# A change to a kernel

A Trainium2 kernel in raw Bass. Each change is traced through the code before it is run; then its result is given, and at the end why.

## The inputs

The reference program's inputs, by name, type and shape:

~~~text
x: float32 [3125, 256]
src: int32 [53125]
dst: int32 [53125]
L0_gnn_w: float32 [1]
L0_gnn_W1: float32 [64, 256]
L0_gnn_W2: float32 [32, 64]
L0_gnn_W3: float32 [256, 32]
L0_mix_Wq: float32 [256, 256]
L0_mix_Wkv: float32 [512, 256]
L0_mix_Wproj: float32 [256, 256]
L0_mix_bproj: float32 [256]
L0_ffn_router_w: float32 [8, 256]
L0_ffn_w1: float32 [8, 256, 256]
L0_ffn_b1: float32 [8, 256]
L0_ffn_w2: float32 [8, 256, 256]
L0_ffn_b2: float32 [8, 256]
~~~

## The kernel

This version passes the check below. Parts that the changes do not touch are left out, as marked.

~~~python
from contextlib import ExitStack
import concourse.bass as bass
import concourse.mybir as mybir
from concourse.alu_op_type import AluOpType as ALU
F32, F16, BF16 = mybir.dt.float32, mybir.dt.float16, mybir.dt.bfloat16
F32R = mybir.dt.float32r
I32, U32 = mybir.dt.int32, mybir.dt.uint32
ACT = mybir.ActivationFunctionType
AX_X = mybir.AxisListType.X
N, D = 3125, 256
NE = 53125
TP = 125
NT = N // TP
J = 5
G = NT // J
EC = NE // TP
P = 128
H1, H2 = 64, 32
NX = 8
HD = 32
NH = D // HD
EPS = 1e-5
MAGIC = 12582912.0
CA, CB = 3 * TP, 2 * TP
SPAN = [(0, CA), (CA, CA + CB)]
WR = J * TP + 1
SPAN_R = [(0, 314), (314, WR)]
W = 5
NG = N // W
NB = NG // TP
GT = TP // W
CODE = 16384
KW = 126
BLOCKS = [(0, 4), (4, 8), (8, 12), (12, 16), (16, 20), (20, 24), (24, 25)]
NBLK = len(BLOCKS)
TURNS = [(0, 7), (7, 13), (13, 19), (19, 25)]
NTURN = len(TURNS)
HALF_TILES = 12
CTX0 = 128
assert NG == NB * TP and GT * W == TP and NE % TP == 0
def build(nc, a, out):
    ztab = nc.dram_tensor("ztab", (N, 3 * H1), BF16, kind="Internal").ap()
    codes = nc.dram_tensor("codes", (NE, 1), F32, kind="Internal").ap()
    with ExitStack() as ctx:
        def sb(name, shape, dt=F32):
            return ctx.enter_context(nc.sbuf_tensor(name, shape, dt))
        def sem(name):
            return ctx.enter_context(nc.semaphore(name))
        bank = [ctx.enter_context(nc.psum_tensor(f"bank{i}", [P, 512], F32)) for i in range(8)]
        agg = bank[0:3]
        lg_ps = bank[3]
        m0, m1, h0, h1 = bank[4:8]
        y0, y1, spare = bank[0:3]
        chunk_ps = (m0, m1)
        turn_ps = (h0, h1)
        mix_ps = h1
        hbank = (m0, m1, h0)
        c0, c1 = h1, lg_ps
        yslot = [b[0:TP, 0:D] for b in (y0, y1)]
        by_token = [c0[0:TP, 0:D], c0[0:TP, D:2 * D], c1[0:TP, 0:D], c1[0:TP, D:2 * D], c0[0:TP, 0:D]]
        class Region:
            def __init__(self, name, words, rounded=False):
                with nc.sbuf_tensor(name, [P, words], F32) as first:
                    self.t, self.at, self.words = first, 0, words
                self.rounded = sb(name + "_r", [P, words], F32R)
            def restart(self):
                self.at = 0
                return self
            def take_rounded(self, rows, n):
                self.at += n
                assert self.at <= self.words
                return self.rounded[0:rows, self.at - n:self.at]
            def take(self, rows, n, dt=F32):
                words = n if dt in (F32, I32) else (n + 1) // 2
                v = self.t[0:rows, self.at:self.at + words]
                self.at += words
                assert self.at <= self.words
                return v if dt == F32 else v.bitcast(dt)[:, 0:n]
        xb = sb("xb", [TP, NT, D])
        r = Region("region_z", NT * H1 + NT * 3 * H1 // 2)
        z = r.take(TP, NT * H1).rearrange("p (t h) -> p t h", t=NT)
# ... lines 82 to 84 left out
        r = Region("region_q", NT * 2 * TP)
        qp_all = r.take(P, NT * 2 * TP).rearrange("p (t n) -> p t n", t=NT)
        r.restart()
        hT = r.take(P, 4 * J * TP).rearrange("p (s f n) -> p s f n", s=2, f=2)
        r = Region("region_a", GT * (KW + P) + NT * P + N + 1)
        koh = r.take(P, 2 * GT * KW, BF16).rearrange("p (s c n) -> p s c n", s=2, c=GT)
        loh = r.take(P, 2 * GT * P, BF16).rearrange("p (s c n) -> p s c n", s=2, c=GT)
        adj = r.take(P, 2 * NT * P, BF16).rearrange("p (s t n) -> p s t n", s=2, t=NT)
        adjT = r.take(P, 2 * N, BF16).rearrange("p (s n) -> p s n", s=2)
        r.restart()
        h1T = r.take(P, (HALF_TILES + 1) * TP)
        x2 = r.take(TP, J * D).rearrange("p (j d) -> p j d", j=J)
        tk = r.take(TP, J * D).rearrange("p (j d) -> p j d", j=J)
        acc = r.take(TP, J * D).rearrange("p (j d) -> p j d", j=J)
        t_hi = r.take_rounded(P, 2 * WR).rearrange("p (k n) -> p k n", k=2)
        t_lo = r.take_rounded(P, 2 * WR).rearrange("p (k n) -> p k n", k=2)
        combT = r.take(NX, J * TP)
        lgT = r.take(NX, J * TP)
        wide = r.take(TP, 2 * J * D).rearrange("p (s j d) -> p s j d", s=2, j=J)
        r.restart()
        spill_rows = r.take(TP, 3 * H1, BF16).rearrange("p (s h) -> p s h", s=3)
        spill_l = r.take(TP, TP, BF16)
        spill_t = r.take(TP, NT + 1, BF16)[:, 0:NT]
        spill_dst = r.take(TP, 1, I32)
        spill_rhs = r.take(TP, N + 1, BF16)[:, 0:N]
        r = Region("region_w1", NX * 2 * D)
        src = r.take(TP, EC, I32)
        gid = r.take(TP, EC)
        rnd = r.take(TP, EC)
        code = r.take(TP, EC)
        diag = r.take(TP, TP)
# ... lines 116 to 156 left out
        ident = sb("ident", [P, P])
# ... lines 158 to 177 left out
        start_i = sb("start_i", [TP, NB], I32)
        held = sb("held", [TP, 1])
        unheld = sb("unheld", [P, 1])
        spill = sb("spill", [P, 1], I32)
        keys = sb("keys", [P, NG, 2], BF16)
        locs = sb("locs", [P, NG, 2], BF16)
        zr = sb("zr", [TP, J, H1])
        mout = sb("mout", [P, 2, D])
        mctx = sb("mctx", [P, 2, P])
        ksum = sb("ksum", [P, 2])
        ksum_of = sb("ksum_of", [P, 2, NH])
        den = sb("den", [TP, 2, NT * NH])
        qn = sb("qn", [P, 2, 2 * TP])
        stats2 = sb("stats2", [TP, J, 6])
        mv2 = sb("mv2", [TP, J, 2])
        std2 = sb("std2", [TP, J])
        rstd2 = sb("rstd2", [TP, J])
        shift2 = sb("shift2", [TP, J])
        lg = sb("lg", [TP, J, NX])
        top = sb("top", [TP, J, NX])
        top_at = sb("top_at", [TP, J, NX], U32)
        top_atf = sb("top_atf", [TP, J, NX])
        ex = sb("ex", [TP, J, NX])
        exs = sb("exs", [TP, J])
        pw = sb("pw", [TP, J, 2])
# ... lines 203 to 212 left out
        t1_ready, t1_copied, zq_ready, z_copied, q_read, kv_ready, k_read, v_read = map(sem, (
            "t1_ready", "t1_copied", "zq_ready", "z_copied", "q_read", "kv_ready", "k_read", "v_read"))
        k_done, qp_done, ctx_used, ctx_ready, ctx_masked, mout_ready, mout_done = map(sem, (
            "k_done", "qp_done", "ctx_used", "ctx_ready", "ctx_masked", "mout_ready", "mout_done"))
        zstep, zparts_done, ztab_stored = map(sem, ("zstep", "zparts_done", "ztab_stored"))
# ... lines 218 to 223 left out
        pad_zeroed, wident_done, koh_done, loh_done, chunk_ready, adj_done = map(sem, (
            "pad_zeroed", "wident_done", "koh_done", "loh_done", "chunk_ready", "adj_done"))
        turn_ready, adjT_act, adjT_dve, summed, agg_ready = map(sem, (
            "turn_ready", "adjT_act", "adjT_dve", "summed", "agg_ready"))
        den_ready, den_inv, widened, den_spread, qn_done, mix_ready, mix_added = map(sem, (
            "den_ready", "den_inv", "widened", "den_spread", "qn_done", "mix_ready", "mix_added"))
# ... lines 230 to 240 left out
        def column(tile):
            return (tile % HALF_TILES) * TP if tile < 2 * HALF_TILES else HALF_TILES * TP
        def rows_of(tile):
            half = tile // HALF_TILES if tile < 2 * HALF_TILES else 0
            return half * H1, (half + 1) * H1
        def block_out(i):
            if i == NBLK - 1:
                return lg_ps[0:H1, 0:TP]
            half = i // 3
            return agg[i % 3][half * H1:(half + 1) * H1, 0:4 * TP]
        def turned_tiles(n, w):
            return turn_ps[n % 2][:].bitcast(BF16)[:, 0:w * P].rearrange("p (t n) -> p t n", t=w)
        block = ctx.enter_context(nc.Block())
        @block.sync
        def _(sp):
            sp.sem_inc(stored, 16)
            def load_x(g):
                rows = a["x"].rearrange("(g t p) d -> g p t d", p=TP, g=G)[g]
                sp.dma_start(xb[0:112, g * J:(g + 1) * J, :], rows[0:112]).then_inc(x_in[g], 16)
                sp.dma_start(xb[112:TP, g * J:(g + 1) * J, :], rows[112:TP]).then_inc(x_in[g], 16)
            load_x(0)
            sp.dma_start(src, a["src"].rearrange("(p c) -> p c", p=TP)).then_inc(edges_in, 16)
# ... lines 263 to 266 left out
            for g in range(1, G):
                load_x(g)
            sp.dma_start(wself[:], a["w"].rearrange("(a b) -> a b", a=1).to_broadcast([TP, 1])).then_inc(gnn_in, 16)
            sp.dma_start(w2g[0:H1, :], a["W2T"]).then_inc(gnn_in, 16)
            sp.dma_start(w2g[H1:2 * H1, :], a["W2T"]).then_inc(gnn_in, 16)
            sp.dma_start(w3g[:], a["W3T"]).then_inc(gnn_in, 16)
            sp.dma_start(bp[:], a["bp"].rearrange("(a d) -> a d", a=1).to_broadcast([TP, D])).then_inc(mix_in, 16)
            sp.dma_start(wp[:], a["WpT"].rearrange("(k p) h -> p k h", p=P)).then_inc(mix_in, 16)
            sp.wait_ge(codes_done, 1)
# ... lines 276 to 294 left out
        def _(pool):
            nc.gpsimd.memset(epsc[:], EPS).then_inc(eps_set, 1)
            nc.gpsimd.memset(ident[:], 0.0).then_inc(pool_step, 1)
            nc.gpsimd.memset(same_head[:], 1.0).then_inc(pool_step, 1)
            nc.gpsimd.memset(ones[:], 1.0)
            nc.gpsimd.memset(zeros[:], 0.0)
            pool.wait_ge(pool_step, 2)
            nc.gpsimd.affine_select(out=ident[:], in_=ident[:], compare_op=ALU.not_equal, fill=1.0, base=0,
                                    pattern=[[-1, P]], channel_multiplier=1).then_inc(pool_set, 1)
# ... lines 304 to 312 left out
            nc.gpsimd.affine_select(out=blocks, in_=blocks, compare_op=ALU.is_ge, fill=0.0, base=0,
                                    pattern=[[-HD, P // HD], [0, HD]], channel_multiplier=1).then_inc(pool_step, 1)
            pool.wait_ge(pool_step, 3)
            nc.gpsimd.affine_select(out=blocks, in_=blocks, compare_op=ALU.is_ge, fill=0.0, base=HD - 1,
                                    pattern=[[HD, P // HD], [0, HD]], channel_multiplier=-1)
            pool.wait_ge(pool_set, 1)
            nc.gpsimd.tensor_copy(ident16[:], ident[:]).then_inc(pool_set, 1)
            for s in range(2):
                last = nc.gpsimd.memset(adj[:, s, :, TP:P], 0.0)
            last.then_inc(pad_zeroed, 1)
            def keep(t):
                pool.wait_ge(xn_done, t + 1)
                nc.gpsimd.tensor_tensor(xb[:, t, :], xb[:, t, :], xn[:, t % 2, :], ALU.add).then_inc(xn_added, 1)
            def split_z(g):
                here = slice(g * J, (g + 1) * J)
                pool.wait_ge(z_copied, (g + 1) * J)
                nc.gpsimd.tensor_copy(zparts[:, here, 0, :], z[:, here, :]).then_inc(zstep, 1)
                pool.wait_ge(zstep, g * 3 + 1)
                nc.gpsimd.tensor_tensor(zr[:], z[:, here, :], zparts[:, here, 0, :], ALU.subtract).then_inc(zstep, 1)
                pool.wait_ge(zstep, g * 3 + 2)
                nc.gpsimd.tensor_copy(zparts[:, here, 1, :], zr[:]).then_inc(zstep, 1)
                pool.wait_ge(zstep, g * 3 + 3)
                nc.gpsimd.tensor_tensor(zparts[:, here, 2, :], zr[:], zparts[:, here, 1, :],
                                        ALU.subtract).then_inc(zparts_done, 1)
            def add_bias(g):
                here = xb[:, g * J:(g + 1) * J, :]
                pool.wait_ge(mix_in, 32)
                pool.wait_ge(xn_added, (g + 1) * J)
                nc.gpsimd.tensor_tensor(here, here, bp[:].rearrange("p (a d) -> p a d", a=1).to_broadcast([TP, J, D]),
                                        ALU.add).then_inc(bp_added, 1)
            for t in range(NT):
                keep(t)
                if t == 3:
                    pool.wait_ge(row_done, 1)
                    for b in range(NB):
                        nc.gpsimd.indirect_dma_start(
                            dst_rows[:, b, :], None, a["dst"].rearrange("(p c) -> p c", p=TP),
                            bass.IndirectOffsetOnAxis(row_i[:, b:b + 1], 0)).then_inc(rows_in[b], 16)
                if t == 6:
                    pool.wait_ge(start_done, 1)
                    pool.wait_ge(codes_stored, 16)
                    for b in range(NB):
                        nc.gpsimd.indirect_dma_start(
                            win[:, b, :], None, codes,
                            bass.IndirectOffsetOnAxis(start_i[:, b:b + 1], 0)).then_inc(wins_landed[b], 16)
                if t % J == J - 1 and t // J >= 1:
                    split_z(t // J - 1)
                    add_bias(t // J - 1)
            split_z(G - 1)
            add_bias(G - 1)
            pool.wait_ge(ztab_stored, 16)
            pool.wait_ge(spill_known, 1)
            with pool.If(pool.value_load(spill[0:1, 0:1], min_val=0, max_val=1) > 0):
                pool.wait_ge(summed, NT)
                pool.sem_inc(spill_summed, 1)
                with pool.Fori(0, EC) as c:
                    pool.wait_ge(spill_summed, c + 1)
                    nc.gpsimd.tensor_copy(spill_dst, dst[:, bass.ds(c, 1)]).then_inc(spill_copied, 1)
                    pool.wait_ge(spill_copied, c + 1)
                    pool.sem_inc(passed, 1)
                    nc.gpsimd.indirect_dma_start(
                        spill_rows.rearrange("p s h -> p (s h)"), None, ztab,
                        bass.IndirectOffsetOnAxis(spill_dst, 0)).then_inc(spill_landed, 16)
                pool.wait_ge(spill_summed, EC + 1)
            for b in range(NB):
                pool.wait_ge(rows_in[b], 16)
                pool.wait_ge(wins_landed[b], 16)
        @block.scalar
        def _(act):
            act.wait_ge(eps_set, 1)
            act.wait_ge(stats_done, 1)
            nc.scalar.activation(std[:, 0:J], mv[:, 0:J, 1], ACT.Sqrt, bias=epsc[:]).then_inc(std_done, 1)
            def copy_transposed(t):
                act.wait_ge(t1_ready, t + 1)
                if t >= 2:
                    act.wait_ge(kv_ready, t - 1)
                nc.scalar.copy(xnT[:, t % 2, :, :], (m0, m1)[t % 2][:, 0:CB].rearrange("p (k n) -> p k n", k=2)
                               ).then_inc(t1_copied, 1)
            def z_q_and_k(t):
                s = t % 2
                act.wait_ge(zq_ready, t + 1)
                nc.scalar.copy(z[:, t, :], (h0, h1)[s][0:TP, 0:H1]).then_inc(z_copied, 1)
                if t >= 2:
                    act.wait_ge(qp_done, t - 1)
                nc.scalar.activation(eq[:, s, :], (h0, h1)[s][:, P:P + CB], ACT.Exp)
                nc.scalar.activation(rq[:, s, :], (h0, h1)[s][:, P:P + CB], ACT.Relu).then_inc(q_read, 1)
                act.wait_ge(kv_ready, t + 1)
                if t >= 2:
                    act.wait_ge(k_done, t - 1)
                nc.scalar.activation(ek[:, s, :], (y0, y1)[s][0:TP, 0:D], ACT.Exp)
                nc.scalar.activation(rk[:, s, :], (y0, y1)[s][0:TP, 0:D], ACT.Relu).then_inc(k_read, 1)
            copy_transposed(0)
            for t in range(NT):
                if t == 2:
                    act.wait_ge(stats_done, 2)
                    nc.scalar.activation(std[:, J:NT], mv[:, J:NT, 1], ACT.Sqrt, bias=epsc[:]).then_inc(std_done, 1)
                if t + 1 < NT:
                    copy_transposed(t + 1)
                z_q_and_k(t)
            def store_chunks(n):
                t, i = divmod(n, NBLK)
                lo, hi = BLOCKS[i]
                act.wait_ge(chunk_ready, n + 1)
                if t >= 2 and i == 0:
                    act.wait_ge(turn_ready, NTURN * (t - 1))
                if n == 0:
                    act.wait_ge(pad_zeroed, 1)
                w = hi - lo
                to = adj[:, t % 2, :, 0:TP].rearrange("p t (c u) -> p c t u", u=W)[:, lo:hi, :, :]
                nc.scalar.copy(to, chunk_ps[n % 2][:, 0:w * TP].rearrange("p (c t u) -> p c t u", c=w, t=NT)
                               ).then_inc(adj_done, 1)
            def store_turned(n):
                t, i = divmod(n, NTURN)
                lo, hi = TURNS[i]
                act.wait_ge(turn_ready, n + 1)
                if t >= 2:
                    act.wait_ge(summed, t - 1)
                nc.scalar.copy(adjT[:, t % 2, lo * TP:hi * TP].rearrange("p (t n) -> p t n", t=hi - lo),
                               turned_tiles(n, hi - lo)[:, :, 0:TP]).then_inc(adjT_act, 1)
            for t in range(-1, NT):
                if t == 0:
                    act.wait_ge(mout_ready, 1)
                    nc.scalar.copy(mout[:].rearrange("p c d -> p (c d)"), mix_ps[:]).then_inc(mout_done, 1)
                for i in range(NBLK):
                    if t + 1 < NT:
                        store_chunks(NBLK * (t + 1) + i)
                    if t >= 0 and i in (1, 4):
                        store_turned(NTURN * t + i // 2)
                if 1 <= t <= NX:
                    if t == 1:
                        act.wait_ge(w1_in, 16)
                        act.wait_ge(ffn_in, 48)
                        nc.scalar.copy(rw_hi[:], rw[:]).then_inc(w1_hi_done, 1)
                    nc.scalar.copy(w1_hi_all[:, t - 1, :, :], w1[:, t - 1, :, :]).then_inc(w1_hi_done, 1)
            def widen(g):
                if g >= 2:
                    act.wait_ge(den_spread, (g - 1) * J)
                heads = den[:, 1, g * J * NH:(g + 1) * J * NH].rearrange("p (n a) -> p n a", a=1)
                nc.scalar.copy(wide[:, g % 2, :, :].rearrange("p j (h a) -> p (j h) a", a=HD),
                               heads.to_broadcast([TP, J * NH, HD])).then_inc(widened, 1)
            act.wait_ge(agg_ready, 1)
            act.wait_ge(den_inv, 1)
            widen(0)
            widen(1)
            for j in range(3):
                nc.scalar.activation(h1T[:, j * 4 * TP:(j + 1) * 4 * TP], agg[j][:, 0:4 * TP], ACT.Relu
                                     ).then_inc(h1_done, 1)
                if j == 0:
                    nc.scalar.activation(h1T[0:H1, 3 * 4 * TP:3 * 4 * TP + TP], lg_ps[0:H1, 0:TP], ACT.Relu
                                         ).then_inc(h1_done, 1)
            for g in range(2, G):
                widen(g)
            for n in range(0, NBLK, 2):
                lo, hi = BLOCKS[n]
                act.wait_ge(g2_ready, n + 1)
                nc.scalar.activation(h2T[:, lo * TP:hi * TP], (m0, m1)[0][0:H2, 0:(hi - lo) * TP], ACT.Relu
                                     ).then_inc(h2_act, 1)
            def token_scale(g):
                act.wait_ge(var2_done, g + 1)
                nc.scalar.activation(std2[:], mv2[:, :, 1], ACT.Sqrt, bias=epsc[:]).then_inc(std2_done, 1)
            def copy_tokens(g):
                for k, (pa, pb) in enumerate(((c0, c1), (y0, y1))):
                    act.wait_ge(t3_ready, g * 2 + (k + 1))
                    for (lo, hi), ps in zip(SPAN, (pa, pb)):
                        nc.scalar.copy(t_hi[:, k, lo:hi], ps[:, 0:hi - lo]).then_inc(t_hi_done, 1)
            token_scale(0)
            copy_tokens(0)
            def group(i, following):
                def gelu(e, halves=range(2)):
                    act.wait_ge(y_ready, J + i * (NX * J) + (max(e, 1) - 1) * J)
                    for f in halves:
                        for v, (lo, hi) in enumerate(SPAN_R):
                            n, hi = 4 * e + 2 * f + v, min(hi, J * TP)
                            act.wait_ge(h_ready, i * (4 * NX) + (n + 1))
                            nc.scalar.activation(hT[:, e % 2, f, lo:hi], hbank[n % 3][:, 0:hi - lo], ACT.Gelu,
                                                 bias=b1[:, e, f:f + 1]).then_inc(h_done, 1)
                act.wait_ge(lgT_ready, i + 1)
                for (lo, hi), ps in zip(SPAN_R, (c0, c1)):
                    hi = min(hi, J * TP)
                    last = nc.scalar.copy(lgT[:, lo:hi], ps[0:NX, 0:hi - lo])
                last.then_inc(lgT_done, 1)
                gelu(0, [0])
                act.wait_ge(top_done, i + 1)
                nc.scalar.activation(ex[:], ex[:], ACT.Exp).then_inc(ex_done, 1)
                gelu(0, [1])
                gelu(1)
                act.wait_ge(ct_ready, i + 1)
                nc.scalar.copy(combT[:, 0:CA], c0[0:NX, 0:CA])
                nc.scalar.copy(combT[:, CA:CA + CB], c1[0:NX, 0:CB]).then_inc(ct_done, 1)
                for e in range(2, NX):
                    gelu(e)
# ... lines 504 to 509 left out
        def _(dve):
            step = [0]
            def link(ins):
                step[0] += 1
                ins.then_inc(dve_step, 1)
                dve.wait_ge(dve_step, step[0])
            def moments(t0, t1, first):
                for t in range(t0, t1):
                    if t % J == 0:
                        dve.wait_ge(x_in[t // J], 32)
                    last = nc.vector.bn_stats(stats[:, t, :], xb[:, t, :])
                link(last)
                for t in range(first, t1):
                    last = nc.vector.bn_aggr(mv[:, t, :], stats[:, t, :])
                return last
            def shifts(t0, t1, n):
                dve.wait_ge(std_done, n)
                link(nc.vector.reciprocal(rstd[:, t0:t1], std[:, t0:t1]))
                nc.vector.scalar_tensor_tensor(shift[:, t0:t1], mv[:, t0:t1, 0], -1.0, rstd[:, t0:t1], ALU.mult,
                                               ALU.mult).then_inc(shift_done, 1)
                dve.wait_ge(shift_done, n)
            def normalize(t):
                if t >= 2:
                    dve.wait_ge(t1_ready, t - 1)
                    dve.wait_ge(xn_added, t - 1)
                nc.vector.tensor_scalar(xn[:, t % 2, :], xb[:, t, :], rstd[:, t:t + 1], shift[:, t:t + 1],
                                        ALU.mult, ALU.add).then_inc(xn_done, 1)
            def values(t):
                s = t % 2
                dve.wait_ge(kv_ready, t + 1)
                dve.wait_ge(k_read, t + 1)
                if t >= 2:
                    dve.wait_ge(ctx_used, t - 1)
                nc.vector.tensor_copy(vb[:, s, :], (y0, y1)[s][0:TP, D:2 * D]).then_inc(v_read, 1)
            def queries(t):
                s = t % 2
                dve.wait_ge(q_read, t + 1)
                nc.vector.scalar_tensor_tensor(qp_all[:, t, :], eq[:, s, :], 1.0, rq[:, s, :], ALU.min, ALU.add
                                               ).then_inc(qp_done, 1)
            def keys_of(t):
                s = t % 2
                dve.wait_ge(k_read, t + 1)
                nc.vector.scalar_tensor_tensor(kb[:, s, :], ek[:, s, :], 1.0, rk[:, s, :], ALU.min, ALU.add
                                               ).then_inc(k_done, 1)
            def make_codes():
# ... lines 555 to 564 left out
                dve.wait_ge(pool_set, 1)
                nc.vector.tensor_scalar(diag, ident[0:TP, 0:TP], gid[:, 0:1], None, ALU.mult).then_inc(diag_done, 1)
            def find_rows():
                dve.wait_ge(iotas_set, 1)
                nc.vector.tensor_scalar(group_code[:], group_of[:], float(CODE), None, ALU.mult)
                dve.wait_ge(first_ready, 1)
                first = spare[0:TP, 0:TP].rearrange("p (a n) -> p a n", a=1).to_broadcast([TP, NB, TP])
                link(nc.vector.tensor_tensor(
                    cmpf, first, group_of[:].rearrange("p (b a) -> p b a", a=1).to_broadcast([TP, NB, TP]), ALU.is_lt))
                link(nc.vector.tensor_reduce(ahead[:], cmpf, AX_X, ALU.add))
                link(nc.vector.tensor_scalar(row_f[:], ahead[:], -1.0, 0.0, ALU.add, ALU.max))
                nc.vector.tensor_copy(row_i[:], row_f[:]).then_inc(row_done, 1)
            def find_starts():
                for b in range(NB):
                    dve.wait_ge(rows_in[b], 16)
                    last = nc.vector.tensor_scalar(below[:, b, :], dst_rows[:, b, :], group_dst[:, b:b + 1], None,
                                                   ALU.is_lt)
                link(last)
                link(nc.vector.tensor_reduce(ahead[:], below, AX_X, ALU.add))
                link(nc.vector.scalar_tensor_tensor(start_f[:], row_f[:], float(EC), ahead[:], ALU.mult, ALU.add))
                nc.vector.tensor_scalar(start_i[:], start_f[:], float(NE - P), None, ALU.min).then_inc(start_done, 1)
            def read_windows():
                for b in range(NB):
# ... lines 588 to 614 left out
            def columns(v, t, n):
                return v[:, t * GT:(t + 1) * GT, :].rearrange("p c (a u) -> p c a u", a=1).to_broadcast(
                    [P, GT, n // 2, 2])
            def counting(n):
                return iota16[:, 0:n].rearrange("p (a m u) -> p a m u", a=1, u=2).to_broadcast([P, GT, n // 2, 2])
            def key_onehots(t):
                if t >= 2:
                    dve.wait_ge(chunk_ready, NBLK * (t - 1))
                nc.vector.tensor_tensor(koh[:, t % 2, :, :].rearrange("p c (m u) -> p c m u", u=2), counting(KW),
                                        columns(keys, t, KW), ALU.is_equal).then_inc(koh_done, 1)
            def local_onehots(t):
                if t >= 2:
                    dve.wait_ge(chunk_ready, NBLK * (t - 1))
                nc.vector.tensor_tensor(loh[:, t % 2, :, :].rearrange("p c (m u) -> p c m u", u=2), counting(P),
                                        columns(locs, t, P), ALU.is_equal).then_inc(loh_done, 1)
# ... lines 630 to 668 left out
            for c in range(2):
                nc.vector.tensor_tensor(mctx[:, c, :], lg_ps[:, CTX0 + c * P:CTX0 + (c + 1) * P], same_head[:], ALU.mult)
            nc.vector.memset(ksum_of[:], 0.0)
            link(nc.vector.tensor_copy(ksum[:], lg_ps[:, CTX0 + 2 * P:CTX0 + 2 * P + 2]))
            for c in range(2):
                heads = slice(c * NH // 2, (c + 1) * NH // 2)
                last = nc.vector.tensor_scalar(ksum_of[:, c, heads],
                                               same_head[:].rearrange("p (h a) -> p h a", a=HD)[:, :, 0],
                                               ksum[:, c:c + 1], None, ALU.mult)
            last.then_inc(ctx_masked, 1)
            dve.wait_ge(bp_added, G)
            def store_turned(n):
                t, i = divmod(n, NTURN)
                lo, hi = TURNS[i]
                dve.wait_ge(turn_ready, n + 1)
                if t >= 2:
                    dve.wait_ge(summed, t - 1)
                nc.vector.tensor_copy(adjT[:, t % 2, lo * TP:hi * TP].rearrange("p (t n) -> p t n", t=hi - lo),
                                      turned_tiles(n, hi - lo)[:, :, 0:TP]).then_inc(adjT_dve, 1)
            def invert():
                dve.wait_ge(den_ready, 1)
                link(nc.vector.tensor_scalar(den[:, 0, :], mix_ps[0:TP, 0:NT * NH], 1e-6, None, ALU.max))
                nc.vector.reciprocal(den[:, 1, :], den[:, 0, :]).then_inc(den_inv, 1)
            def divide(t):
                dve.wait_ge(den_spread, t + 1)
                if t >= 2:
                    dve.wait_ge(mix_ready, t - 1)
                nc.vector.tensor_tensor(qn[:, t % 2, :], turn_ps[t % 2][:, 0:CB], qp_all[:, t, :],
                                        ALU.mult).then_inc(qn_done, 1)
            def mix_add(t):
                dve.wait_ge(mix_ready, t + 1)
                nc.vector.tensor_tensor(xb[:, t, :], xb[:, t, :], chunk_ps[t % 2][0:TP, 0:D], ALU.add
                                        ).then_inc(mix_added, 1)
            for t in range(NT):
                if t + 2 < NT:
                    key_onehots(t + 2)
                store_turned(NTURN * t + 1)
                if t + 2 < NT:
                    local_onehots(t + 2)
                store_turned(NTURN * t + 3)
                if 2 <= t <= NX + 1:
                    e = t - 2
                    if e == 0:
                        dve.wait_ge(w1_hi_done, 1)
                        nc.vector.tensor_tensor(rw_lo[:], rw[:], rw_hi[:].bitcast(F32), ALU.subtract)
                    dve.wait_ge(w1_hi_done, e + 2)
                    nc.vector.tensor_tensor(w1_lo[:, e, :, :], w1[:, e, :, :], w1_hi_all[:, e, :, :].bitcast(F32),
                                            ALU.subtract).then_inc(w1_lo_done, 1)
            with dve.If(dve.value_load(spill[0:1, 0:1], min_val=0, max_val=1) > 0):
                dve.wait_ge(summed, NT)
                with dve.Fori(0, EC) as c:
                    dve.wait_ge(spill_landed, c * 16 + 16)
                    dve.sem_inc(passed, 1)
                    nc.vector.tensor_scalar(spill_l, iota16[0:TP, 0:TP], local[:, bass.ds(c, 1)], None, ALU.is_equal)
                    nc.vector.tensor_scalar(spill_t, iota16[0:TP, 0:NT], tile_of[:, bass.ds(c, 1)], None,
                                            ALU.is_equal).then_inc(spill_step, 1)
                    dve.wait_ge(spill_step, c + 1)
                    nc.vector.tensor_tensor(
                        spill_rhs.rearrange("p (t l) -> p t l", t=NT),
                        spill_l.rearrange("p (a l) -> p a l", a=1).to_broadcast([TP, NT, TP]),
                        spill_t.rearrange("p (t a) -> p t a", a=1).to_broadcast([TP, NT, TP]), ALU.mult
                    ).then_inc(spill_ready, 1)
                dve.wait_ge(spill_summed, EC)
            dve.sem_inc(values_free, 1)
            invert()
            divide(0)
            for t in range(NT):
                if t + 1 < NT:
                    divide(t + 1)
                mix_add(t)
            for n in range(1, NBLK, 2):
                lo, hi = BLOCKS[n]
                dve.wait_ge(g2_ready, n + 1)
                nc.vector.tensor_scalar(h2T[:, lo * TP:hi * TP], (m0, m1)[1][0:H2, 0:(hi - lo) * TP], 0.0, None,
                                        ALU.max).then_inc(h2_dve, 1)
            def chain(ins):
                link(ins)
            def add_graph(g, tiles):
                for j in tiles:
                    dve.wait_ge(g3_ready, g * J + (2, 2, 4, 4, 5)[j])
                    nc.vector.scalar_tensor_tensor(x2[:, j, :], by_token[j], 0.0, xb[:, g * J + j, :],
                                                   ALU.max, ALU.add).then_inc(x2_done, 1)
                for j in tiles:
                    dve.wait_ge(x2_done, g * J + (j + 1))
                    nc.vector.bn_stats(stats2[:, j, :], x2[:, j, :]).then_inc(stats2_done, 1)
            def variance(g):
                dve.wait_ge(stats2_done, g * J + J)
                for j in range(J):
                    last = nc.vector.bn_aggr(mv2[:, j, :], stats2[:, j, :])
                last.then_inc(var2_done, 1)
            def normalize_tokens(g):
                dve.wait_ge(std2_done, g + 1)
                chain(nc.vector.reciprocal(rstd2[:], std2[:]))
                chain(nc.vector.scalar_tensor_tensor(shift2[:], mv2[:, :, 0], -1.0, rstd2[:], ALU.mult, ALU.mult))
                for j in range(J):
                    last = nc.vector.tensor_scalar(tk[:, j, :], x2[:, j, :], rstd2[:, j:j + 1], shift2[:, j:j + 1],
                                                   ALU.mult, ALU.add)
                last.then_inc(tk_done, 1)
            def low_tokens(g):
                for k, (pa, pb) in enumerate(((c0, c1), (y0, y1))):
                    for v, ((lo, hi), ps) in enumerate(zip(SPAN, (pa, pb))):
                        dve.wait_ge(t_hi_done, g * 4 + (k * 2 + v + 1))
                        last = nc.vector.tensor_tensor(t_lo[:, k, lo:hi], ps[:, 0:hi - lo],
                                                       t_hi[:, k, lo:hi].bitcast(F32), ALU.subtract)
                last.then_inc(t_lo_done, 1)
# ... lines 774 to 818 left out
                def add_expert(e, tiles):
                    for j in tiles:
                        q = e * J + j
                        dve.wait_ge(y_ready, i * (NX * J) + (q + J + 1))
                        if e == 1:
                            dve.wait_ge(acc_set, i * J + (j + 1))
                        if e > 1:
                            dve.wait_ge(y_read, i * (NX * J) + (q - J + 3))
                        nc.vector.scalar_tensor_tensor(acc[:, j, :], yslot[q % 2], comb[:, j, e:e + 1], acc[:, j, :],
                                                       ALU.mult, ALU.add).then_inc(y_read, 1)
# ... lines 829 to 851 left out
        def _(pe):
            def zero(ps, start):
                w = ps.shape[-1]
                return nc.tensor.matmul(ps, zeros[:, 0:ps.shape[0]], zeros[:, 0:w], start=start, stop=not start,
                                        skip_group_check=True)
            nctx = 2 * P + 2
            pe.wait_ge(pool_set, 1)
            def transpose(t):
                pe.wait_ge(xn_done, t + 1)
                if t >= 2:
                    pe.wait_ge(t1_copied, t - 1)
                for k in range(2):
                    last = nc.tensor.transpose((m0, m1)[t % 2][:, k * TP:(k + 1) * TP],
                                               xn[:, t % 2, k * P:(k + 1) * P], ident[0:TP, 0:TP])
                last.then_inc(t1_ready, 1)
# ... lines 867 to 906 left out
            for t in range(NT):
# ... lines 908 to 925 left out
                if t == 12:
                    pe.wait_ge(keys_done, 1)
                    nc.tensor.transpose(spare[:, 0:TP], value[:, 4, :], ident[0:TP, 0:TP]).then_inc(turned, 1)
            context(NT - 1)
            zero(lg_ps[:, CTX0:CTX0 + nctx], False).then_inc(ctx_ready, 1)
            def count_chunks(n):
                t, i = divmod(n, NBLK)
                lo, hi = BLOCKS[i]
                if i == 0:
                    pe.wait_ge(koh_done, t + 1)
                    pe.wait_ge(loh_done, t + 1)
                if n >= 2:
                    pe.wait_ge(adj_done, n - 1)
                for c in range(lo, hi):
                    last = nc.tensor.matmul(chunk_ps[n % 2][:, (c - lo) * TP:(c - lo + 1) * TP], loh[:, t % 2, c, :],
                                            koh[:, t % 2, c, 0:TP], start=True, stop=True)
                last.then_inc(chunk_ready, 1)
            def turn(n):
                t, i = divmod(n, NTURN)
                lo, hi = TURNS[i]
                if i == 0:
                    pe.wait_ge(adj_done, NBLK * (t + 1))
                if n == 1:
                    pe.wait_ge(mout_done, 1)
                if n >= 2:
                    if n % 2 == 0:
                        pe.wait_ge(adjT_act, n // 2)
                    else:
                        pe.wait_ge(adjT_dve, n // 2)
                for k in range(lo, hi):
                    last = nc.tensor.transpose(turned_tiles(n, hi - lo)[:, k - lo, :], adj[:, t % 2, k, :], ident16[:])
                last.then_inc(turn_ready, 1)
            def add_up(t, i):
                if i == 0:
                    pe.wait_ge(adjT_act, NTURN // 2 * (t + 1))
                    pe.wait_ge(adjT_dve, NTURN // 2 * (t + 1))
                last = None
                for part in range(3):
                    for b in ((i, i + 3) if i < 3 else (NBLK - 1,)):
                        lo, hi = BLOCKS[b]
                        last = nc.tensor.matmul(block_out(b), zparts[:, t, part, :], adjT[0:TP, t % 2, lo * TP:hi * TP],
                                                start=False, stop=False, skip_group_check=True)
                if i == 3:
                    first, end = rows_of(t)
                    to = agg[(t % HALF_TILES) // 4][first:end, (t % 4) * TP:(t % 4 + 1) * TP] if t < NT - 1 else \
                        lg_ps[0:H1, 0:TP]
                    last = nc.tensor.matmul(to, z[:, t, :], wident[:], start=False, stop=False, skip_group_check=True)
                    last.then_inc(summed, 1)
            pe.wait_ge(pool_set, 2)
            pe.wait_ge(k_read, NT)
            pe.wait_ge(v_read, NT)
            pe.wait_ge(keys_done, 2)
            for ps in agg:
                zero(ps[:], True)
            pe.wait_ge(z_copied, NT)
            pe.wait_ge(q_read, NT)
            pe.wait_ge(zparts_done, G)
            pe.wait_ge(wident_done, 1)
            for t in range(-1, NT + 1):
                if t == 0:
                    pe.wait_ge(mix_in, 32)
                    pe.wait_ge(ctx_masked, 1)
                    for c in range(2):
                        last = nc.tensor.matmul(mix_ps[:, c * D:(c + 1) * D], mctx[:, c, :], wp[:, c, :],
                                                start=True, stop=True)
                    last.then_inc(mout_ready, 1)
                for i in range(NBLK):
                    if t + 1 < NT:
                        count_chunks(NBLK * (t + 1) + i)
                    if 0 <= t < NT and i in (0, 2, 4, 5):
                        turn(NTURN * t + (i + 1) // 2)
                    if t >= 1 and i < 4:
                        add_up(t - 1, i)
            with pe.If(pe.value_load(spill[0:1, 0:1], min_val=0, max_val=1) > 0):
                with pe.Fori(0, EC) as c:
                    pe.wait_ge(spill_ready, c + 1)
                    for part in range(3):
                        for b, (lo, hi) in enumerate(BLOCKS):
                            last = nc.tensor.matmul(block_out(b), spill_rows[:, part, :], spill_rhs[:, lo * TP:hi * TP],
                                                    start=False, stop=False, skip_group_check=True)
                    last.then_inc(spill_summed, 1)
            for ps in agg:
                zero(ps[:, 0:4 * TP], False)
            zero(lg_ps[:, 0:TP], False).then_inc(agg_ready, 1)
            for t in range(NT):
                for c in range(2):
                    last = nc.tensor.matmul(mix_ps[0:TP, t * NH:(t + 1) * NH], qp_all[:, t, c * TP:(c + 1) * TP],
                                            ksum_of[:, c, :], start=(c == 0), stop=(c == 1))
            last.then_inc(den_ready, 1)
            def spread(t):
                pe.wait_ge(widened, t // J + 1)
                if t == 1:
                    pe.wait_ge(den_inv, 1)
                if t >= 2:
                    pe.wait_ge(qn_done, t - 1)
                for c in range(2):
                    last = nc.tensor.transpose(turn_ps[t % 2][:, c * TP:(c + 1) * TP], wide[:, t // J % 2, t % J, c * P:(c + 1) * P],
                                               ident[0:TP, 0:TP])
                last.then_inc(den_spread, 1)
            def attend(t):
                pe.wait_ge(qn_done, t + 1)
                if t >= 2:
                    pe.wait_ge(mix_added, t - 1)
                for c in range(2):
                    last = nc.tensor.matmul(chunk_ps[t % 2][0:TP, 0:D], qn[:, t % 2, c * TP:(c + 1) * TP], mout[:, c, :],
                                            start=(c == 0), stop=(c == 1))
                last.then_inc(mix_ready, 1)
            pe.wait_ge(adj_done, NBLK * NT)
            spread(0)
            for t in range(NT):
                if t + 1 < NT:
                    spread(t + 1)
                attend(t)
            pe.wait_ge(mix_added, NT)
            for n, (lo, hi) in enumerate(BLOCKS):
                half = (n // 3) * H1 if n < NBLK - 1 else 0
                at = (n % 3) * 4 * TP if n < NBLK - 1 else 3 * 4 * TP
                pe.wait_ge(h1_done, 4)
                if n >= 2:
                    if n % 2 == 0:
                        pe.wait_ge(h2_act, n // 2)
                    else:
                        pe.wait_ge(h2_dve, n // 2)
                nc.tensor.matmul((m0, m1)[n % 2][0:H2, 0:(hi - lo) * TP], w2g[half:half + H1, :],
                                 h1T[half:half + H1, at:at + (hi - lo) * TP], start=True, stop=True
                                 ).then_inc(g2_ready, 1)
            def graph3(g, tiles):
                pe.wait_ge(h2_act, 4)
                pe.wait_ge(h2_dve, 3)
                for j in tiles:
                    if j == 4:
                        pe.wait_ge(x2_done, g * J + 2)
                    nc.tensor.matmul(by_token[j], h2T[:, (g * J + j) * TP:(g * J + j + 1) * TP], w3g[:],
                                     start=True, stop=True).then_inc(g3_ready, 1)
            def transpose_tokens(g):
                pe.wait_ge(tk_done, g + 1)
                for k, (pa, pb) in enumerate(((c0, c1), (y0, y1))):
                    if k == 1:
                        pe.wait_ge(y_read, g * (NX * J) + 2)
                    for j in range(J):
                        ps = pa[:, j * TP:(j + 1) * TP] if j < 3 else pb[:, (j - 3) * TP:(j - 2) * TP]
                        last = nc.tensor.transpose(ps, tk[:, j, k * P:(k + 1) * P], ident[0:TP, 0:TP])
                    last.then_inc(t3_ready, 1)
# ... lines 1069 to 1077 left out
                def product(ps, hi_lo, lo, hi):
                    steps = [(k, w, t) for k in range(2) for w, t in ((0, t_hi), (0, t_lo), (1, t_hi))]
                    for n, (k, w, t) in enumerate(steps):
                        last = nc.tensor.matmul(ps, hi_lo[w][:, k, :], t[:, k, lo:hi],
                                                start=(n == 0), stop=(n == len(steps) - 1))
                    return last
# ... lines 1084 to 1087 left out
                def first_layer(e, halves=range(2)):
                    for f in halves:
                        parts = [w[:, e, :, f * P:(f + 1) * P] for w in (w1_hi_all, w1_lo)]
                        for v, (lo, hi) in enumerate(SPAN_R):
                            n = 4 * e + 2 * f + v
                            pe.wait_ge(h_done, i * (4 * NX) + max(n + 1, 3))
                            product(hbank[n % 3][:, 0:hi - lo], parts, lo, hi).then_inc(h_ready, 1)
                def second_layer(e, tiles=range(J)):
                    pe.wait_ge(h_done, i * (4 * NX) + (4 * e + 7))
                    for j in tiles:
                        q = e * J + j
                        pe.wait_ge(y_read, i * (NX * J) + (q + 1))
                        for f in range(2):
                            last = nc.tensor.matmul(yslot[q % 2], hT[:, e % 2, f, j * TP:(j + 1) * TP],
                                                    w2[:, e, f, :], start=(f == 0), stop=(f == 1))
                        last.then_inc(y_ready, 1)
# ... lines 1104 to 1139 left out
def kernel(**inputs):
# ... lines 1141 to 1154 left out
    a = {k: nc.dram_tensor(f"in_{k}", v.shape, mybir.dt.from_np(v.dtype), kind="ExternalInput").ap()
         for k, v in arrays.items()}
    out = nc.dram_tensor("out", (N, D), F32, kind="ExternalOutput").ap()
# ... lines 1158 to 1161 left out
~~~

## The check

Each version is built for the chip and then run in the instruction-level simulator with its race detector on. The run must end, and the outputs must be finite and agree with the reference within bounds. A version can fail by a data race, a semaphore race, a deadlock, NaN or inf, wrong values, a read of memory that it has not written, or a refusal by the build. The simulator fills memory that was never written with NaN and refuses most reads of bytes that still belong to an earlier tile.

## Change 1, to the kernel above

~~~diff
--- before.py
+++ after.py
@@ -53,7 +53,7 @@
         y0, y1, spare = bank[0:3]
         chunk_ps = (m0, m1)
         turn_ps = (h0, h1)
-        mix_ps = h1
+        spread_ps, mix_ps = h0, h1
         hbank = (m0, m1, h0)
         c0, c1 = h1, lg_ps
         yslot = [b[0:TP, 0:D] for b in (y0, y1)]
@@ -100,7 +100,6 @@
         t_lo = r.take_rounded(P, 2 * WR).rearrange("p (k n) -> p k n", k=2)
         combT = r.take(NX, J * TP)
         lgT = r.take(NX, J * TP)
-        wide = r.take(TP, 2 * J * D).rearrange("p (s j d) -> p s j d", s=2, j=J)
         r.restart()
         spill_rows = r.take(TP, 3 * H1, BF16).rearrange("p (s h) -> p s h", s=3)
         spill_l = r.take(TP, TP, BF16)
@@ -187,6 +186,7 @@
         ksum = sb("ksum", [P, 2])
         ksum_of = sb("ksum_of", [P, 2, NH])
         den = sb("den", [TP, 2, NT * NH])
+        wide = sb("wide", [TP, 2, D])
         qn = sb("qn", [P, 2, 2 * TP])
         stats2 = sb("stats2", [TP, J, 6])
         mv2 = sb("mv2", [TP, J, 2])
@@ -360,6 +360,13 @@
                     add_bias(t // J - 1)
             split_z(G - 1)
             add_bias(G - 1)
+            pool.wait_ge(den_inv, 1)
+            for t in range(NT):
+                if t >= 2:
+                    pool.wait_ge(den_spread, t - 1)
+                heads = den[:, 1, t * NH:(t + 1) * NH].rearrange("p (h a) -> p h a", a=1)
+                nc.gpsimd.tensor_copy(wide[:, t % 2, :].rearrange("p (h a) -> p h a", a=HD),
+                                      heads.to_broadcast([TP, NH, HD])).then_inc(widened, 1)
             pool.wait_ge(ztab_stored, 16)
             pool.wait_ge(spill_known, 1)
             with pool.If(pool.value_load(spill[0:1, 0:1], min_val=0, max_val=1) > 0):
@@ -444,24 +451,13 @@
                         act.wait_ge(ffn_in, 48)
                         nc.scalar.copy(rw_hi[:], rw[:]).then_inc(w1_hi_done, 1)
                     nc.scalar.copy(w1_hi_all[:, t - 1, :, :], w1[:, t - 1, :, :]).then_inc(w1_hi_done, 1)
-            def widen(g):
-                if g >= 2:
-                    act.wait_ge(den_spread, (g - 1) * J)
-                heads = den[:, 1, g * J * NH:(g + 1) * J * NH].rearrange("p (n a) -> p n a", a=1)
-                nc.scalar.copy(wide[:, g % 2, :, :].rearrange("p j (h a) -> p (j h) a", a=HD),
-                               heads.to_broadcast([TP, J * NH, HD])).then_inc(widened, 1)
             act.wait_ge(agg_ready, 1)
-            act.wait_ge(den_inv, 1)
-            widen(0)
-            widen(1)
             for j in range(3):
                 nc.scalar.activation(h1T[:, j * 4 * TP:(j + 1) * 4 * TP], agg[j][:, 0:4 * TP], ACT.Relu
                                      ).then_inc(h1_done, 1)
                 if j == 0:
                     nc.scalar.activation(h1T[0:H1, 3 * 4 * TP:3 * 4 * TP + TP], lg_ps[0:H1, 0:TP], ACT.Relu
                                          ).then_inc(h1_done, 1)
-            for g in range(2, G):
-                widen(g)
             for n in range(0, NBLK, 2):
                 lo, hi = BLOCKS[n]
                 act.wait_ge(g2_ready, n + 1)
@@ -693,12 +689,13 @@
                 dve.wait_ge(den_spread, t + 1)
                 if t >= 2:
                     dve.wait_ge(mix_ready, t - 1)
-                nc.vector.tensor_tensor(qn[:, t % 2, :], turn_ps[t % 2][:, 0:CB], qp_all[:, t, :],
+                nc.vector.tensor_tensor(qn[:, t % 2, :], spread_ps[:, 0:CB], qp_all[:, t, :],
                                         ALU.mult).then_inc(qn_done, 1)
             def mix_add(t):
                 dve.wait_ge(mix_ready, t + 1)
-                nc.vector.tensor_tensor(xb[:, t, :], xb[:, t, :], chunk_ps[t % 2][0:TP, 0:D], ALU.add
+                nc.vector.tensor_tensor(xb[:, t, :], xb[:, t, :], mix_ps[0:TP, 0:D], ALU.add
                                         ).then_inc(mix_added, 1)
+            invert()
             for t in range(NT):
                 if t + 2 < NT:
                     key_onehots(t + 2)
@@ -706,6 +703,9 @@
                 if t + 2 < NT:
                     local_onehots(t + 2)
                 store_turned(NTURN * t + 3)
+                divide(t)
+                if t >= 1:
+                    mix_add(t - 1)
                 if 2 <= t <= NX + 1:
                     e = t - 2
                     if e == 0:
@@ -730,12 +730,7 @@
                     ).then_inc(spill_ready, 1)
                 dve.wait_ge(spill_summed, EC)
             dve.sem_inc(values_free, 1)
-            invert()
-            divide(0)
-            for t in range(NT):
-                if t + 1 < NT:
-                    divide(t + 1)
-                mix_add(t)
+            mix_add(NT - 1)
             for n in range(1, NBLK, 2):
                 lo, hi = BLOCKS[n]
                 dve.wait_ge(g2_ready, n + 1)
@@ -946,7 +941,11 @@
                 if i == 0:
                     pe.wait_ge(adj_done, NBLK * (t + 1))
                 if n == 1:
-                    pe.wait_ge(mout_done, 1)
+                    pe.wait_ge(den_inv, 1)
+                if t >= 1 and i == 0:
+                    pe.wait_ge(qn_done, t)
+                if t >= 2 and i == 1:
+                    pe.wait_ge(mix_added, t - 1)
                 if n >= 2:
                     if n % 2 == 0:
                         pe.wait_ge(adjT_act, n // 2)
@@ -971,6 +970,27 @@
                         lg_ps[0:H1, 0:TP]
                     last = nc.tensor.matmul(to, z[:, t, :], wident[:], start=False, stop=False, skip_group_check=True)
                     last.then_inc(summed, 1)
+            def denominators():
+                pe.wait_ge(mout_done, 1)
+                for t in range(NT):
+                    for c in range(2):
+                        last = nc.tensor.matmul(mix_ps[0:TP, t * NH:(t + 1) * NH], qp_all[:, t, c * TP:(c + 1) * TP],
+                                                ksum_of[:, c, :], start=(c == 0), stop=(c == 1))
+                last.then_inc(den_ready, 1)
+            def spread(t):
+                pe.wait_ge(widened, t + 1)
+                pe.wait_ge(adjT_act, NTURN // 2 * (t + 1))
+                for c in range(2):
+                    last = nc.tensor.transpose(spread_ps[:, c * TP:(c + 1) * TP], wide[:, t % 2, c * P:(c + 1) * P],
+                                               ident[0:TP, 0:TP])
+                last.then_inc(den_spread, 1)
+            def attend(t):
+                pe.wait_ge(qn_done, t + 1)
+                pe.wait_ge(adjT_dve, NTURN // 2 * min(t + 2, NT))
+                for c in range(2):
+                    last = nc.tensor.matmul(mix_ps[0:TP, 0:D], qn[:, t % 2, c * TP:(c + 1) * TP], mout[:, c, :],
+                                            start=(c == 0), stop=(c == 1))
+                last.then_inc(mix_ready, 1)
             pe.wait_ge(pool_set, 2)
             pe.wait_ge(k_read, NT)
             pe.wait_ge(v_read, NT)
@@ -989,13 +1009,18 @@
                         last = nc.tensor.matmul(mix_ps[:, c * D:(c + 1) * D], mctx[:, c, :], wp[:, c, :],
                                                 start=True, stop=True)
                     last.then_inc(mout_ready, 1)
+                    denominators()
                 for i in range(NBLK):
                     if t + 1 < NT:
                         count_chunks(NBLK * (t + 1) + i)
-                    if 0 <= t < NT and i in (0, 2, 4, 5):
-                        turn(NTURN * t + (i + 1) // 2)
+                    if 0 <= t < NT and i in (0, 1, 3, 4):
+                        turn(NTURN * t + (0, 1, 3, 4).index(i))
                     if t >= 1 and i < 4:
                         add_up(t - 1, i)
+                    if 0 <= t < NT and i == 5:
+                        spread(t)
+                    if t >= 1 and i == 6:
+                        attend(t - 1)
             with pe.If(pe.value_load(spill[0:1, 0:1], min_val=0, max_val=1) > 0):
                 with pe.Fori(0, EC) as c:
                     pe.wait_ge(spill_ready, c + 1)
@@ -1007,35 +1032,6 @@
             for ps in agg:
                 zero(ps[:, 0:4 * TP], False)
             zero(lg_ps[:, 0:TP], False).then_inc(agg_ready, 1)
-            for t in range(NT):
-                for c in range(2):
-                    last = nc.tensor.matmul(mix_ps[0:TP, t * NH:(t + 1) * NH], qp_all[:, t, c * TP:(c + 1) * TP],
-                                            ksum_of[:, c, :], start=(c == 0), stop=(c == 1))
-            last.then_inc(den_ready, 1)
-            def spread(t):
-                pe.wait_ge(widened, t // J + 1)
-                if t == 1:
-                    pe.wait_ge(den_inv, 1)
-                if t >= 2:
-                    pe.wait_ge(qn_done, t - 1)
-                for c in range(2):
-                    last = nc.tensor.transpose(turn_ps[t % 2][:, c * TP:(c + 1) * TP], wide[:, t // J % 2, t % J, c * P:(c + 1) * P],
-                                               ident[0:TP, 0:TP])
-                last.then_inc(den_spread, 1)
-            def attend(t):
-                pe.wait_ge(qn_done, t + 1)
-                if t >= 2:
-                    pe.wait_ge(mix_added, t - 1)
-                for c in range(2):
-                    last = nc.tensor.matmul(chunk_ps[t % 2][0:TP, 0:D], qn[:, t % 2, c * TP:(c + 1) * TP], mout[:, c, :],
-                                            start=(c == 0), stop=(c == 1))
-                last.then_inc(mix_ready, 1)
-            pe.wait_ge(adj_done, NBLK * NT)
-            spread(0)
-            for t in range(NT):
-                if t + 1 < NT:
-                    spread(t + 1)
-                attend(t)
             pe.wait_ge(mix_added, NT)
             for n, (lo, hi) in enumerate(BLOCKS):
                 half = (n // 3) * H1 if n < NBLK - 1 else 0
~~~

### Trace

1. The diff, in order.
 - `spread_ps, mix_ps = h0, h1` names bank h0 for the spread; h1 keeps `mix_ps`.
 - `wide` leaves region_a and becomes its own `[TP, 2, D]` buffer, 2 KiB per partition.
 - Pool gains a widening loop over 25 tiles: reads `den`, writes `wide[:, t % 2]`, waits `den_inv` and `den_spread`, increments `widened`.
 - ACT loses `widen` and its `den_inv` wait.
 - DVE: `divide` reads h0 and `mix_add` reads h1. `invert()` moves before the tile loop, `divide(t)` and `mix_add(t - 1)` go into it, and `mix_add(NT - 1)` follows the spill branch.
 - `turn` gets waits on `den_inv`, `qn_done` and `mix_added`.
 - PE gains `denominators`, `spread` and `attend` before the main loop. Turns move to i = 0, 1, 3, 4, spread to i = 5 and attend of the previous tile to i = 6.
 - The PE tail loops and `pe.wait_ge(adj_done, NBLK * NT)` are removed.

2. Are the denominators ready in time? At PE t = 0 the mout matmuls follow `ctx_masked` >= 1, then `denominators()` waits `mout_done` >= 1, so ACT has read h1. `ksum_of` is covered by `ctx_masked`. `qp_all` is written by DVE instructions; their calls are in lines left out, and the `ctx_masked` increment comes late on the same DVE queue, which the Trainium skill's PSUM page calls strict FIFO. The linked `ksum` copy also precedes it. `invert` waits `den_ready` 1, and `turn(1)` waits `den_inv` 1 before it overwrites h1. No conflict in the opening trip.

3. Pool widening. The source is `[TP, 8, 1]` broadcast to `[TP, 8, 32]`, the destination 256 columns viewed the same way. Both are in SBUF, so Pool may use them. Tile 2 reuses slot 0 after `den_spread` >= 1, which is `spread(0)` complete; tile 24 waits 23, which covers `spread(22)`. PE waits `widened` >= t + 1. The value is written before its read.

4. Can the new order deadlock? First trip:
 - PE t = 0 runs `turn(0)`, `turn(1)` after `den_inv`, then `turn(2)`, `turn(3)`.
 - ACT stores turn 0 at i = 1 and turn 2 at i = 4; the chunks before those stores are issued by PE at i <= 4.
 - PE at i = 5 needs `adjT_act` >= 2 and `widened` >= 1. Pool gets there after `add_bias(4)` and `den_inv`, with no dependency on the spill branch.
 - DVE `divide(0)` follows `den_spread` 1.

 Middle trip, t = 10:
 - `turn(40)` waits `qn_done` 10 (`divide(9)`, DVE trip 9) and `adjT_act` 20.
 - `turn(41)` waits `mix_added` 9, which is `mix_add(8)`, run in DVE trip 9 after `attend(8)` in PE trip 9.
 - `spread(10)` at i = 5 enables `divide(10)`; `attend(9)` at i = 6 waits `qn_done` 10 and `adjT_dve` 22, both possible by then.
 - PE trip 11 needs `koh_done` and `loh_done` 13, produced earlier in DVE trip 10.

 No cycle appears. In the spill branch PE has already issued `attend(24)`, so DVE's late `mix_add(24)` blocks nobody inside that branch.

5. Bank h0. `spread(t)` waits `adjT_act` 2(t + 1), so both ACT reads of tile t are complete. The next `turn(4(t + 1))` waits `qn_done` t + 1, so `divide(t)` has read h0. At the end `attend(24)` waits `qn_done` 25, before any expert write to h0. h0 is closed.

6. `qn` slots. `divide(t)` for t >= 2 waits `mix_ready` t - 1, which is `attend(t - 2)`. At t = 24 it waits 23, so slot 0 is free. Closed.

7. The removed `adj_done` wait protected m0 and m1 before the layer-two matmuls. `turn(96)` has i = 0 and waits `adj_done` 7 * 25 = 175, so all chunk reads are over. Closed. c0 is h1, guarded later by `mix_added` 25.

8. Bank h1 in the steady state. Successive `attend` calls write the same `mix_ps[0:TP, 0:D]`, where the old code alternated m0 and m1. Does `attend` wait for the previous `mix_add`? Its own waits are `qn_done` and `adjT_dve` only. For `attend(9)` in PE trip 10, the preceding `turn(41)` waited `mix_added` 9, so `mix_add(8)` has read. For `attend(1)` in trip 2, `turn(9)` waited `mix_added` 1. `attend(0)` has no predecessor. In these trips the protection comes from `turn`.

9. The last trip, t = 25. The guard `0 <= t < NT` removes every turn. PE then runs `add_up(24, 0..3)` and `attend(24)`. Previously, at t = 24, `turn(97)` waited `mix_added` 23, which covers `mix_add(22)`, and `attend(23)` wrote h1 at i = 6. `mix_add(23)` must read that result before `attend(24)` overwrites it, which requires `mix_added` 24. The waits on PE after `attend(23)` are:
 - `add_up(24, 0)`: `adjT_act` 50, `adjT_dve` 50;
 - `attend(24)`: `qn_done` 25, `adjT_dve` min(26, 25) * 2 = 50.

10. Could `qn_done` 25 imply `mix_add(23)`? DVE trip 24 issues `divide(24)` first, then `mix_add(23)`. `divide(24)` increments `qn_done` to 25 and needs only `den_spread` 25 and `mix_ready` 23. FIFO order on DVE puts the read after that increment, so it is not covered. `adjT_dve` 50 comes from `store_turned(99)`, still earlier. The wait for `mix_added` 25 lies after `attend(24)`. No PE wait after `attend(23)` and before the write of `attend(24)` names a later DVE instruction.

11. Consequence: DVE's read of `mix_ps[0:TP, 0:D]` in `mix_add(23)` and PE's write of the same bytes in `attend(24)` are unordered. The `add_up(24, ...)` matmuls put time between them, but time is not an order. The PSUM page also asks for a semaphore guard per bank and quadrant when TensorE writes against a VectorE reader. Values may come out right in the simulator's timing, but the race detector compares orders.

12. Other places. The 2 KiB growth cannot be summed with declarations left out. The `mout` read is covered by `mout_done`. `xb` is covered by `bp_added` before the DVE loop. `wide` no longer aliases one-hots still in use.

13. Forecast: the only fault found is the write after read on bank h1 at the drain trip, missing `mix_added` 24. It lacks an ordering on every schedule, with no deadlock or build fault found ahead of it, so a data race is expected.

Verdict before the run: it fails with a data race (chance of passing: 6 in 100).

### Result

The version failed with a data race.

~~~text
PsumBankConflict: PSUM bank conflict (core 0): PE WRITE(bank7) and the earlier DVE READ(bank7) both use PSUM bank 7, partitions 0-31, and nothing orders them: the earlier instruction is DVE instruction #358 and engine PE is only synchronized with DVE instructions through #357.
Prior Instruction I-2460 : DVE TensorTensor wait:S[mix_ready]>=24 out=[dt.float32@xb_set+5888:[[6400, 125], [1, 256]]] in=[dt.float32@xb_set+5888:[[6400, 125], [1, 256]], dt.float32@bank7_set:[[512, 125], [1, 256]]] op=AluOpType.add  update:S[mix_added]++1
Current Instruction I-6706 :  PE Matmult wait:S[adjT_dve]>=50 out=[dt.float32@bank7_set:[[512, 125], [1, 256]]] in=[dt.float32@mout_set:[[512, 128], [1, 256]], dt.float32@qn_set:[[500, 128], [1, 125]]] start_tensor_calc=True stop_tensor_calc=False tile_size=(128, 128) tile_position=(0, 0) 
~~~

## Trying a fix

Steps 9 to 11 found it: the DVE read waiting `mix_ready` 24 is `mix_add(23)`, the PE write waiting `adjT_dve` 50 is `attend(24)`, both on bank7, `h1`. `attend` itself must wait `mix_added` >= t, because the last trip has no `turn`.

~~~diff
--- before.py
+++ after.py
@@ -988,4 +988,6 @@
                 pe.wait_ge(qn_done, t + 1)
                 pe.wait_ge(adjT_dve, NTURN // 2 * min(t + 2, NT))
+                if t >= 1:
+                    pe.wait_ge(mix_added, t)
                 for c in range(2):
                     last = nc.tensor.matmul(mix_ps[0:TP, 0:D], qn[:, t % 2, c * TP:(c + 1) * TP], mout[:, c, :],
~~~

`attend(24)` now waits `mix_added` 24, so `mix_add(23)` has read `h1`. That add needs `mix_ready` 24 from `attend(23)` and `den_spread` 25 through `divide(24)`, both issued earlier by PE, so no cycle arises. For tiles 1 to 23 the preceding `turn` already waited the same count. `spread` needs no twin, since `turn(96)` waits `qn_done` 24. The remaining risk is a hidden fault in left-out lines or in the added 2 KiB. Chance of passing: 88 in 100.

The patched version passed the check.

The pass confirms that the missing order at `attend(24)` was the only fault the check found, and that the added wait closes no cycle in the simulator; the patched version was not run on a chip. It cures the fault. For tiles 1 to 23 the wait repeats the count that `turn` already waited, so the only new order is that of `mix_add(23)` before `attend(24)` on `h1`, which is the one that was missing.

## Why change 1 failed

The deciding rule, that two engines on one PSUM bank and quadrant need an order, is in the message and in the Trainium skill's PSUM page. Before the change, `attend` alternated `chunk_ps[t % 2]` and itself waited `mix_added` t - 1, with no help from `turn`. That page measures `PSUM_COLLISION` and wrong read data when such accesses overlap, so on a chip the read can return wrong data if they do; not run.

The trace in hindsight. The forecast before the run of the change was right. Steps 9 and 10 decided it, and both hold: no `turn` in the last trip, and `qn_done` 25 raised before `mix_add(23)`. Step 2 rests partly on left-out lines for `qp_all`, and takes queue order as cover for its earlier writes. Step 12 left the space total open; the failing build ran in the simulator, so it fitted. Its last sentence is false: by the printed sizes the old `wide` took words 9219 to 11778 of region_a, which lie over `adj` and `adjT`, while the one-hots `koh` and `loh` end at word 6349. Step 7 leaves out that in the old kernel the removed `adj_done` wait stood before `attend`, which wrote m0 and m1 ahead of the layer-two matmuls; its conclusion stands. The pass of the patched version settles the deadlock and bank h0 doubts of steps 4 and 5 for the simulator only. The trace named no second fault, and the patched version showed none.

To carry over. When a loop is software-pipelined and a buffer or PSUM bank is reused from trip to trip, check the drain trip: a wait that guards the reuse may sit in a helper that the last trip skips. For the final write, list every wait that the writing engine still passes after the write before it, and see that one of them covers the last read.
